# A change to a kernel

A Trainium2 kernel in Tile for eight cores. Each change is traced through the code before it is run; then its result is given, and at the end why.

## The inputs

From the reference program:

~~~python
kernel_name = 'mk_seq_preln_d1_jaxref_r2_4bee9c'
~~~

The reference program's inputs, by name, type and shape, before any split over the cores:

~~~text
L0_attn_x: bfloat16 [8, 1024, 512]
L0_attn_in_proj_w: bfloat16 [2048, 512]
L0_attn_conv_w: bfloat16 [1024, 1, 4]
L0_attn_conv_b: bfloat16 [1024]
L0_attn_x_proj_w: bfloat16 [33, 1024]
L0_attn_dt_w: bfloat16 [1024, 1]
L0_attn_dt_b: bfloat16 [1024]
L0_attn_A_log: bfloat16 [16]
L0_attn_D_param: bfloat16 [1024]
L0_attn_out_proj_w: bfloat16 [512, 1024]
L0_ffn_rhs: bfloat16 [512, 512]
~~~

## The kernel

This version passes the check below. Lines that stand in the diff are not repeated here, as marked.

~~~python
from contextlib import ExitStack
from concourse import bass, mybir
from concourse.kernels.custom_comms.mesh import tile_mesh_allgather_device
from concourse.masks import make_identity
# ... lines 5 to 10 stand in the diff
L = 1024
D = 512
DI = 1024
# ... lines 14 to 20 stand in the diff
    nc = tc.nc
    out = outs[0]
    es = ExitStack()
    const = es.enter_context(tc.tile_pool(name="const", bufs=1))
    big = es.enter_context(tc.tile_pool(name="big", bufs=1))
    psum = es.enter_context(tc.tile_pool(name="psum", bufs=4, space=bass.MemoryType.PSUM))
# ... lines 27 to 84 stand in the diff
        if flip[0]:
# ... lines 86 to 284 stand in the diff
            qT = po.tile([128, D], BF16, name="qT")
            nc.scalar.copy(out=qT[:], in_=pt[:, 0:D])
            pa2 = ps()
# ... lines 288 to 298 stand in the diff
~~~

## The check

Each version is built for the chip and then run in the instruction-level simulator with its race detector on. The run must end, and the outputs must be finite and agree with the reference within bounds. A version can fail by a data race, a semaphore race, a deadlock, NaN or inf, wrong values, a read of memory that it has not written, or a refusal by the build. The simulator fills memory that was never written with NaN and refuses most reads of bytes that still belong to an earlier tile. Tile gives a tile its slot at its first write; tiles of one tag take their slots in the order in which the code first writes them, while other ready work may be reordered; a deadlock over slots is found when the kernel is built.

## Change 1, to the kernel above

~~~diff
--- before.py
+++ after.py
@@ -5,6 +5,7 @@
 F32 = mybir.dt.float32
 BF16 = mybir.dt.bfloat16
 FP16 = mybir.dt.float16
+I32 = mybir.dt.int32
 ACT = mybir.ActivationFunctionType
 OP = mybir.AluOpType
 AX = mybir.AxisListType
@@ -14,7 +15,10 @@
 S = 16
 NCH = 8
 CLN = 23.02585092994046
+DEAD = 87.5
 MAGIC = 12582912.0
+RW = 2 * DI + 66
+TS = (16, 32, 64, 128)
 def input_shard_spec():
     return {"L0_attn_x": (("core_a", "core_b", "hbm"), None, None)}
 def kernel(tc, ins, outs):
@@ -27,58 +31,65 @@
     def ps(dtype=F32):
         n = 1024 if dtype == F32 else 2048
         return psum.tile([128, n], dtype, tag="ps", name="ps")
+    x_sb = big.tile([128, NCH, D], BF16, name="x_sb")
+    xv = ins["L0_attn_x"].rearrange("o (c p) d -> p (o c) d", p=128)
+    xcT = big.tile([128, 8, L], BF16, name="xcT")
+    szT = big.tile([128, 8, L], BF16, name="szT")
+    du = big.tile([128, NCH, RW], BF16, name="du")
+    woT = big.tile([128, 8, D], BF16, name="woT")
+    rq = big.tile([128, 4, D], BF16, name="rq")
+    rsb = big.tile([128, D], F32, name="rsb")
+    yT = big.tile([128, 8, L], BF16, name="yT")
+    wraw = du[:].rearrange("p c w -> p (c w)")[:, 0:16 * D].rearrange("p (b d) -> p b d", d=D)
+    xn = szT[:, 0:4, :].rearrange("p a (b d) -> p (a b) d", d=D)
+    win_v = ins["L0_attn_in_proj_w"].rearrange("(b p) c -> p b c", p=128)
+    for q4 in range(4):
+        nc.sync.dma_start(out=x_sb[:, 2 * q4:2 * q4 + 2], in_=xv[:, 2 * q4:2 * q4 + 2])
+    for q4 in range(4):
+        nc.scalar.dma_start(out=wraw[:, 4 * q4:4 * q4 + 4], in_=win_v[:, 4 * q4:4 * q4 + 4])
     ident = const.tile([128, 128], BF16, name="ident")
     make_identity(nc, ident[:])
-    tri_inc = const.tile([128, 128], BF16, name="tri_inc")
-    tri_str = const.tile([128, 128], FP16, name="tri_str")
-    tri_inc16 = const.tile([128, 128], FP16, name="tri_inc16")
-    nc.gpsimd.memset(tri_inc[:], 1.0)
-    nc.gpsimd.affine_select(out=tri_inc[:], in_=tri_inc[:], pattern=[[1, 128]], compare_op=OP.is_ge,
-                            fill=0.0, base=0, channel_multiplier=-1)
-    nc.vector.tensor_copy(out=tri_inc16[:], in_=tri_inc[:])
-    nc.gpsimd.memset(tri_str[:], 1.0)
-    nc.gpsimd.affine_select(out=tri_str[:], in_=tri_str[:], pattern=[[1, 128]], compare_op=OP.is_ge,
-                            fill=0.0, base=-1, channel_multiplier=-1)
+    cb = const.tile([128, 2, 8], BF16, name="cb")
+    convw = const.tile([128, 8, 4], BF16, name="convw")
+    nc.gpsimd.dma_start(out=convw[:], in_=ins["L0_attn_conv_w"].rearrange("(b p) o k -> p b (o k)", p=128))
+    nc.gpsimd.dma_start(out=cb[:, 0, :], in_=ins["L0_attn_conv_b"].rearrange("(b p) -> p b", p=128))
+    nc.gpsimd.dma_start(out=cb[:, 1, :], in_=ins["L0_attn_D_param"].rearrange("(b p) -> p b", p=128))
+    xpraw = const.tile([33, DI], BF16, name="xpraw")
+    nc.sync.dma_start(out=xpraw[:], in_=ins["L0_attn_x_proj_w"][:, :])
+    a_raw = const.tile([128, S], BF16, name="a_raw")
+    nc.sync.dma_start(out=a_raw[:], in_=ins["L0_attn_A_log"][None, :].broadcast_to([128, S]))
+    dtw = const.tile([128, DI], BF16, name="dtw")
+    nc.sync.dma_start(out=dtw[:], in_=ins["L0_attn_dt_w"].rearrange("d o -> o d").broadcast_to([128, DI]))
+    dtb = const.tile([128, DI], BF16, name="dtb")
+    nc.sync.dma_start(out=dtb[:], in_=ins["L0_attn_dt_b"][None, :].broadcast_to([128, DI]))
+    convw_f = const.tile([128, 8, 4], F32, name="convw_f")
+    nc.vector.tensor_copy(out=convw_f[:], in_=convw[:])
+    cbf = const.tile([128, 2, 8], F32, name="cbf")
+    nc.vector.tensor_copy(out=cbf[:], in_=cb[:])
+    cln = const.tile([128, 1], F32, name="cln")
+    nc.vector.memset(cln[:], CLN)
+    tri_inc = const.tile([128, 4, 128], BF16, name="tri_inc")
+    tri_str = const.tile([128, 4, 128], FP16, name="tri_str")
+    tri_i16 = const.tile([128, 128], FP16, name="tri_i16")
+    for tile_, base in ((tri_inc, 0), (tri_str, -1)):
+        nc.gpsimd.memset(tile_[:], 1.0)
+        nc.gpsimd.affine_select(out=tile_[:], in_=tile_[:], pattern=[[0, 4], [1, 128]], compare_op=OP.is_ge,
+                                fill=0.0, base=base, channel_multiplier=-1)
+        for i, T in enumerate(TS[:3]):
+            nc.gpsimd.affine_select(out=tile_[:, i, :], in_=tile_[:, i, :], pattern=[[-T, 128 // T], [0, T]],
+                                    compare_op=OP.is_ge, fill=0.0, base=0, channel_multiplier=1)
+    nc.vector.tensor_copy(out=tri_i16[:], in_=tri_inc[:, 3, :])
     sel127 = const.tile([128, 128], BF16, name="sel127")
     nc.gpsimd.memset(sel127[:], 1.0)
     nc.gpsimd.affine_select(out=sel127[:], in_=sel127[:], pattern=[[0, 128]], compare_op=OP.is_ge,
                             fill=0.0, base=-127, channel_multiplier=1)
-    a_raw = const.tile([128, S], BF16, name="a_raw")
-    nc.sync.dma_start(out=a_raw[:], in_=ins["L0_attn_A_log"][None, :].broadcast_to([128, S]))
-    a_sc = const.tile([128, S], F32, name="a_sc")
-    nc.scalar.activation(a_sc[:], a_raw[:], ACT.Exp)
-    dtw = const.tile([128, DI], BF16, name="dtw")
-    nc.sync.dma_start(out=dtw[:], in_=ins["L0_attn_dt_w"].rearrange("d o -> o d").broadcast_to([128, DI]))
-    dtb = const.tile([128, DI], BF16, name="dtb")
-    nc.sync.dma_start(out=dtb[:], in_=ins["L0_attn_dt_b"][None, :].broadcast_to([128, DI]))
-    convw = const.tile([128, 8, 4], BF16, name="convw")
-    nc.sync.dma_start(out=convw[:], in_=ins["L0_attn_conv_w"].rearrange("(b p) o k -> p b (o k)", p=128))
-    convw_f = const.tile([128, 8, 4], F32, name="convw_f")
-    nc.vector.tensor_copy(out=convw_f[:], in_=convw[:])
-    cb = const.tile([128, 2, 8], BF16, name="cb")
-    nc.sync.dma_start(out=cb[:, 0, :], in_=ins["L0_attn_conv_b"].rearrange("(b p) -> p b", p=128))
-    nc.sync.dma_start(out=cb[:, 1, :], in_=ins["L0_attn_D_param"].rearrange("(b p) -> p b", p=128))
-    cbf = const.tile([128, 2, 8], F32, name="cbf")
-    nc.vector.tensor_copy(out=cbf[:], in_=cb[:])
-    xcT = big.tile([128, 8, L], BF16, name="xcT")
-    szT = big.tile([128, 8, L], BF16, name="szT")
-    x_sb = big.tile([128, NCH, D], BF16, name="x_sb")
-    nc.sync.dma_start(out=x_sb[:], in_=ins["L0_attn_x"].rearrange("o (c p) d -> p (o c) d", p=128))
-    woT = big.tile([128, 8, D], BF16, name="woT")
-    rq = big.tile([128, 4, D], BF16, name="rq")
-    rsb = big.tile([128, D], F32, name="rsb")
-    xp = big.tile([128, NCH, 33], F32, name="xp")
-    delta = big.tile([128, NCH, DI], BF16, name="delta")
-    u = big.tile([128, NCH, DI], BF16, name="u")
-    def transpose_blocks(dst_fn, src_fn, n, k_of):
-        i = 0
-        while i < n:
-            cnt = min(16, n - i)
-            p = ps(BF16)
-            for j in range(cnt):
-                nc.tensor.transpose(p[:, j * 128:(j + 1) * 128], src_fn(i + j), ident[:])
-            dst_fn(i, cnt, p)
-            i += cnt
+    ind = const.tile([128, NCH, 32], FP16, name="ind")
+    nc.gpsimd.memset(ind[:], 0.0)
+    for tl, T in enumerate(TS):
+        for c in range(NCH):
+            nc.vector.memset(ind[0:T, c, tl * 8 + c:tl * 8 + c + 1], 1.0)
+    id32 = const.tile([32, 32], F32, name="id32")
+    nc.vector.tensor_copy(out=id32[:], in_=ident[0:32, 0:32])
     flip = [0]
     def evac(dst, src):
         flip[0] ^= 1
@@ -86,199 +97,307 @@
             nc.vector.tensor_copy(out=dst, in_=src)
         else:
             nc.scalar.copy(out=dst, in_=src)
-    def layernorm_stats(pool, src, n, name):
-        st = pool.tile([128, n, 6], F32, name=name + "st", tag=name + "st")
-        mv = pool.tile([128, n, 2], F32, name=name + "mv", tag=name + "mv")
-        for c in range(n):
-            nc.vector.bn_stats(out=st[:, c, :], in_=src(c))
+    wk = es.enter_context(tc.tile_pool(name="wk", bufs=2))
+    pes = ExitStack()
+    pa = pes.enter_context(tc.tile_pool(name="pa", bufs=1))
+    xnT = pa.tile([128, 4, L], BF16, name="xnT")
+    winT = pa.tile([128, 4, 2 * DI], BF16, name="winT")
+    xpT = pa.tile([128, 8, 33], BF16, name="xpT")
+    diag = pa.tile([128, 8, 4, 128], BF16, name="diag")
+    xi = pa.tile([128, 8, L + 3], BF16, name="xi")
+    st = pa.tile([128, NCH, 6], F32, name="st")
+    mv = pa.tile([128, NCH, 2], F32, name="mv")
+    rs = pa.tile([128, NCH], F32, name="rs")
+    nc.vector.memset(xi[:, :, 0:3], 0.0)
+    def win_transposes(b):
+        p = ps(BF16)
+        for k in range(4):
+            for j in range(4):
+                nc.tensor.transpose(p[:, (k * 4 + j) * 128:(k * 4 + j + 1) * 128], wraw[:, b + j, k * 128:(k + 1) * 128], ident[:])
+        evac(winT[:, :, b * 128:(b + 4) * 128], p[:].rearrange("p (k t) -> p k t", k=4))
+    for g in range(2):
+        cs = slice(4 * g, 4 * g + 4)
+        for c in range(4 * g, 4 * g + 4):
+            nc.vector.bn_stats(out=st[:, c, :], in_=x_sb[:, c, :])
             nc.vector.bn_aggr(out=mv[:, c, :], in_=st[:, c, :])
-        rs = pool.tile([128, n], F32, name=name + "rs", tag=name + "rs")
-        nc.vector.tensor_scalar(out=rs[:], in0=mv[:, :, 1], scalar1=1e-5, scalar2=None, op0=OP.add)
-        nc.scalar.activation(rs[:], rs[:], ACT.Sqrt)
-        nc.vector.reciprocal(out=rs[:], in_=rs[:])
-        return mv, rs
-    with tc.tile_pool(name="pa", bufs=1) as pa:
-        mv, rs = layernorm_stats(pa, lambda c: x_sb[:, c, :], NCH, "ln1")
-        xn = pa.tile([128, NCH, D], BF16, name="xn")
-        for c in range(NCH):
+        nc.vector.tensor_scalar(out=rs[:, cs], in0=mv[:, cs, 1], scalar1=1e-5, scalar2=None, op0=OP.add)
+        nc.scalar.activation(rs[:, cs], rs[:, cs], ACT.Sqrt)
+        nc.vector.reciprocal(out=rs[:, cs], in_=rs[:, cs])
+        for c in range(4 * g, 4 * g + 4):
             nc.vector.tensor_scalar(out=xn[:, c, :], in0=x_sb[:, c, :], scalar1=mv[:, c, 0:1], scalar2=rs[:, c:c + 1],
                                     op0=OP.subtract, op1=OP.mult)
-        xnT = pa.tile([128, 4, L], BF16, name="xnT")
-        for cp in range(0, NCH, 4):
-            p = ps(BF16)
-            for c in range(4):
-                for k in range(4):
-                    nc.tensor.transpose(p[:, (k * 4 + c) * 128:(k * 4 + c + 1) * 128], xn[:, cp + c, k * 128:(k + 1) * 128], ident[:])
-            evac(xnT[:, :, cp * 128:(cp + 4) * 128], p[:].rearrange("p (k t) -> p k t", k=4))
-        winT = pa.tile([128, 4, 2 * DI], BF16, name="winT")
-        wraw = pa.tile([128, 16, D], BF16, name="wraw")
-        nc.sync.dma_start(out=wraw[:, 0:8], in_=ins["L0_attn_in_proj_w"][0:DI, :].rearrange("(b p) c -> p b c", p=128))
-        nc.scalar.dma_start(out=wraw[:, 8:16], in_=ins["L0_attn_in_proj_w"][DI:2 * DI, :].rearrange("(b p) c -> p b c", p=128))
-        for b in range(0, 16, 4):
-            p = ps(BF16)
-            for k in range(4):
-                for j in range(4):
-                    nc.tensor.transpose(p[:, (k * 4 + j) * 128:(k * 4 + j + 1) * 128], wraw[:, b + j, k * 128:(k + 1) * 128], ident[:])
-            evac(winT[:, :, b * 128:(b + 4) * 128], p[:].rearrange("p (k t) -> p k t", k=4))
-        xpraw = pa.tile([33, DI], BF16, name="xpraw")
-        nc.sync.dma_start(out=xpraw[:], in_=ins["L0_attn_x_proj_w"][:, :])
-        xpT = pa.tile([128, 8, 33], BF16, name="xpT")
         p = ps(BF16)
-        for k in range(8):
-            nc.tensor.transpose(p[:, k * 34:k * 34 + 33], xpraw[:, k * 128:(k + 1) * 128], ident[0:33, 0:33])
-        nc.vector.tensor_copy(out=xpT[:], in_=p[:, 0:8 * 34].rearrange("p (k t) -> p k t", t=34)[:, :, 0:33])
-        woraw = pa.tile([128, 4, DI], BF16, name="woraw")
-        nc.scalar.dma_start(out=woraw[:], in_=ins["L0_attn_out_proj_w"].rearrange("(b p) d -> p b d", p=128))
-        for k0 in range(0, 8, 4):
-            p = ps(BF16)
-            for k in range(4):
-                for b in range(4):
-                    nc.tensor.transpose(p[:, (k * 4 + b) * 128:(k * 4 + b + 1) * 128], woraw[:, b, (k0 + k) * 128:(k0 + k + 1) * 128], ident[:])
-            evac(woT[:, k0:k0 + 4, :], p[:].rearrange("p (k t) -> p k t", k=4))
-        rraw = pa.tile([128, 4, D], BF16, name="rraw")
-        nc.scalar.dma_start(out=rraw[:], in_=ins["L0_ffn_rhs"].rearrange("(b p) d -> p b d", p=128))
-        rT = pa.tile([128, 4, D], BF16, name="rT")
-        p = ps(BF16)
-        for n in range(4):
-            for b in range(4):
-                nc.tensor.transpose(p[:, (n * 4 + b) * 128:(n * 4 + b + 1) * 128], rraw[:, b, n * 128:(n + 1) * 128], ident[:])
-        evac(rT[:], p[:].rearrange("p (k t) -> p k t", k=4))
-        rsc = pa.tile([128, 4], F32, name="rsc")
-        nc.vector.tensor_reduce(out=rsc[:], in_=rT[:], axis=AX.X, op=OP.max, apply_absolute_value=True)
-        nc.vector.tensor_scalar(out=rsc[:], in0=rsc[:], scalar1=1e-12, scalar2=1.0 / 127.0, op0=OP.max, op1=OP.mult)
-        rin = pa.tile([128, 4], F32, name="rin")
-        nc.vector.reciprocal(out=rin[:], in_=rsc[:])
-        rqf = pa.tile([128, 4, D], F32, name="rqf")
-        rqT = pa.tile([128, 4, D], BF16, name="rqT")
-        for n in range(4):
-            nc.vector.tensor_scalar(out=rqf[:, n, :], in0=rT[:, n, :], scalar1=rin[:, n:n + 1], scalar2=MAGIC, op0=OP.mult, op1=OP.add)
-            nc.vector.tensor_scalar(out=rqT[:, n, :], in0=rqf[:, n, :], scalar1=-MAGIC, scalar2=None, op0=OP.add)
-        p = ps(BF16)
-        for k in range(4):
-            for n in range(4):
-                nc.tensor.transpose(p[:, (k * 4 + n) * 128:(k * 4 + n + 1) * 128], rqT[:, n, k * 128:(k + 1) * 128], ident[:])
-        evac(rq[:], p[:].rearrange("p (k t) -> p k t", k=4))
-        scr = nc.dram_tensor("rscale_scr", [4, 128], F32)
-        nc.sync.dma_start(out=scr[:, :].rearrange("n p -> p n"), in_=rsc[:])
-        nc.sync.dma_start(out=rsb[:], in_=scr[:, :].rearrange("n p -> (n p)")[None, :].broadcast_to([128, D]))
-        diag = pa.tile([128, 32, 128], BF16, name="diag")
-        for i in range(32):
-            nc.gpsimd.tensor_scalar(out=diag[:, i, :], in0=ident[:], scalar1=convw_f[:, i // 4, i % 4:i % 4 + 1], scalar2=0.0,
-                                    op0=OP.mult, op1=OP.add)
-        xi = pa.tile([128, 8, L + 3], BF16, name="xi")
-        nc.vector.memset(xi[:, :, 0:3], 0.0)
-        for b in range(8):
-            p = ps()
-            for h in range(2):
-                for k in range(4):
-                    nc.tensor.matmul(p[:, h * 512:(h + 1) * 512], winT[:, k, b * 128:(b + 1) * 128], xnT[:, k, h * 512:(h + 1) * 512],
-                                     start=(k == 0), stop=(k == 3))
+        for c in range(4):
+            for k in range(4):
+                nc.tensor.transpose(p[:, (k * 4 + c) * 128:(k * 4 + c + 1) * 128], xn[:, 4 * g + c, k * 128:(k + 1) * 128], ident[:])
+        evac(xnT[:, :, g * 512:(g + 1) * 512], p[:].rearrange("p (k t) -> p k t", k=4))
+        win_transposes(4 * g)
+    p = ps(BF16)
+    for k in range(8):
+        nc.tensor.transpose(p[:, k * 34:k * 34 + 33], xpraw[:, k * 128:(k + 1) * 128], ident[0:33, 0:33])
+    nc.vector.tensor_copy(out=xpT[:], in_=p[:, 0:8 * 34].rearrange("p (k t) -> p k t", t=34)[:, :, 0:33])
+    DVE_CONV = (1, 3, 6)
+    for b in range(8):
+        if b not in DVE_CONV:
+            for t in range(4):
+                nc.gpsimd.tensor_scalar(out=diag[:, b, t, :], in0=ident[:], scalar1=convw_f[:, b, t:t + 1], scalar2=0.0,
+                                        op0=OP.mult, op1=OP.add)
+    dD = const.tile([128, 8, 128], BF16, name="dD")
+    for b in range(8):
+        nc.gpsimd.tensor_scalar(out=dD[:, b, :], in0=ident[:], scalar1=cbf[:, 1, b:b + 1], scalar2=0.0, op0=OP.mult, op1=OP.add)
+    def xi_mm(b):
+        p = ps()
+        for h in range(2):
+            for k in range(4):
+                nc.tensor.matmul(p[:, h * 512:(h + 1) * 512], winT[:, k, b * 128:(b + 1) * 128], xnT[:, k, h * 512:(h + 1) * 512],
+                                 start=(k == 0), stop=(k == 3))
+        if b in DVE_CONV:
+            nc.scalar.copy(out=xi[:, b, 3:], in_=p[:])
+        else:
             evac(xi[:, b, 3:], p[:])
+    def conv(b):
+        if b in DVE_CONV:
+            acc = pa.tile([128, L], F32, name="acc", tag="acc", bufs=1)
+            nc.vector.tensor_scalar(out=acc[:], in0=xi[:, b, 0:L], scalar1=convw_f[:, b, 0:1], scalar2=None, op0=OP.mult)
+            for t in range(1, 4):
+                nc.vector.scalar_tensor_tensor(out=acc[:], in0=xi[:, b, t:t + L], scalar=convw_f[:, b, t:t + 1], in1=acc[:],
+                                               op0=OP.mult, op1=OP.add)
+            src = acc[:]
+        else:
             p2 = ps()
             for h in range(2):
                 for t in range(4):
-                    nc.tensor.matmul(p2[:, h * 512:(h + 1) * 512], diag[:, b * 4 + t, :], xi[:, b, h * 512 + t:h * 512 + t + 512],
+                    nc.tensor.matmul(p2[:, h * 512:(h + 1) * 512], diag[:, b, t, :], xi[:, b, h * 512 + t:h * 512 + t + 512],
                                      start=(t == 0), stop=(t == 3))
-            nc.scalar.activation(xcT[:, b, :], p2[:], ACT.Silu, bias=cbf[:, 0, b:b + 1])
-        for b in range(8):
-            p = ps()
-            for h in range(2):
-                for k in range(4):
-                    nc.tensor.matmul(p[:, h * 512:(h + 1) * 512], winT[:, k, DI + b * 128:DI + (b + 1) * 128], xnT[:, k, h * 512:(h + 1) * 512],
-                                     start=(k == 0), stop=(k == 3))
-            nc.scalar.activation(szT[:, b, :], p[:], ACT.Silu)
+            src = p2[:]
+        nc.scalar.activation(xcT[:, b, :], src, ACT.Silu, bias=cbf[:, 0, b:b + 1])
+    for b in range(8):
+        xi_mm(b)
+        if b:
+            conv(b - 1)
+        if b == 3:
+            win_transposes(8)
+        if b == 6:
+            win_transposes(12)
+    conv(7)
+    a_sc = const.tile([128, S], F32, name="a_sc")
+    amin = const.tile([128, 1], F32, name="amin")
+    bc = [du[:, c, 2 * DI:RW].bitcast(F32) for c in range(NCH)]
+    for c in range(NCH):
         p = ps()
-        for c in range(NCH):
-            for k in range(8):
-                nc.tensor.matmul(p[:, c * 64:c * 64 + 33], xcT[:, k, c * 128:(c + 1) * 128], xpT[:, k, :], start=(k == 0), stop=(k == 7))
-        nc.vector.tensor_copy(out=xp[:], in_=p[:, 0:512].rearrange("p (c t) -> p c t", t=64)[:, :, 0:33])
-        for c in range(NCH):
-            zd = pa.tile([128, DI], F32, name="zd", bufs=2)
-            nc.vector.scalar_tensor_tensor(out=zd[:], in0=dtw[:], scalar=xp[:, c, 0:1], in1=dtb[:], op0=OP.mult, op1=OP.add)
-            nc.scalar.activation(delta[:, c, :], zd[:], ACT.Softplus)
-            p = ps(BF16)
-            for k in range(8):
-                nc.tensor.transpose(p[:, k * 128:(k + 1) * 128], xcT[:, k, c * 128:(c + 1) * 128], ident[:])
-            nc.vector.tensor_tensor(out=u[:, c, :], in0=p[:, 0:1024], in1=delta[:, c, :], op=OP.mult)
-    ypool = es.enter_context(tc.tile_pool(name="ypool", bufs=1))
-    yT = ypool.tile([128, 8, L], F32, name="yT")
-    for b in range(8):
-        nc.gpsimd.tensor_scalar(out=yT[:, b, :], in0=xcT[:, b, :], scalar1=cbf[:, 1, b:b + 1], scalar2=0.0, op0=OP.mult, op1=OP.add)
-    wes = ExitStack()
-    wk = wes.enter_context(tc.tile_pool(name="wk", bufs=2))
-    def state_pass(s):
+        for k in range(8):
+            nc.tensor.matmul(p[:, 0:33], xcT[:, k, c * 128:(c + 1) * 128], xpT[:, k, :], start=(k == 0), stop=(k == 7))
+        nc.vector.tensor_copy(out=bc[c], in_=p[:, 0:33])
+        zd = wk.tile([128, DI], F32, name="zd", tag="zd")
+        nc.vector.scalar_tensor_tensor(out=zd[:], in0=dtw[:], scalar=bc[c][:, 0:1], in1=dtb[:], op0=OP.mult, op1=OP.add)
+        nc.scalar.activation(du[:, c, 0:DI], zd[:], ACT.Softplus)
+    nc.scalar.activation(a_sc[:], a_raw[:], ACT.Exp)
+    nc.vector.tensor_reduce(out=amin[:], in_=a_sc[:, 1:S], axis=AX.X, op=OP.min)
+    for c in range(NCH):
+        p = ps(BF16)
+        for k in range(8):
+            nc.tensor.transpose(p[:, k * 128:(k + 1) * 128], xcT[:, k, c * 128:(c + 1) * 128], ident[:])
+        nc.vector.tensor_tensor(out=du[:, c, DI:2 * DI], in0=p[:, 0:1024], in1=du[:, c, 0:DI], op=OP.mult)
+    fl = ps()
+    for c in range(NCH):
+        mm = wk.tile([128, DI], FP16, name="m", tag="m")
+        nc.vector.tensor_scalar(out=mm[:], in0=du[:, c, 0:DI], scalar1=amin[:, 0:1], scalar2=CLN, op0=OP.mult, op1=OP.min)
+        for h in range(2):
+            nc.tensor.matmul(fl[0:32, h * 512:(h + 1) * 512], ind[:, c, :], mm[:, h * 512:(h + 1) * 512], start=(c == 0), stop=(c == 7))
+    fmin = const.tile([32, 1], F32, name="fmin")
+    nc.vector.tensor_reduce(out=fmin[:], in_=fl[0:32, :], axis=AX.X, op=OP.min)
+    ft = ps()
+    nc.tensor.matmul(ft[0:1, 0:32], fmin[:], id32[:], start=True, stop=True)
+    fv = const.tile([1, 8], F32, name="fv")
+    nc.vector.tensor_reduce(out=fv[:, 0:1], in_=ft[0:1, 0:8], axis=AX.X, op=OP.min)
+    nc.vector.tensor_reduce(out=fv[:, 1:3], in_=ft[0:1, 8:16].rearrange("p (a b) -> p a b", b=4), axis=AX.X, op=OP.min)
+    nc.vector.tensor_reduce(out=fv[:, 3:7], in_=ft[0:1, 16:24].rearrange("p (a b) -> p a b", b=2), axis=AX.X, op=OP.min)
+    nc.vector.tensor_reduce(out=fv[:, 7:8], in_=ft[0:1, 24:32], axis=AX.X, op=OP.min)
+    fi = const.tile([1, 8], I32, name="fi")
+    nc.vector.tensor_scalar(out=fi[:], in0=fv[:], scalar1=DEAD, scalar2=None, op0=OP.is_ge)
+    def decay(dl, uu, s, tr, use_act):
+        m = wk.tile([128, DI], FP16, name="m", tag="m")
+        nc.vector.tensor_scalar(out=m[:], in0=dl, scalar1=a_sc[:, s:s + 1], scalar2=CLN, op0=OP.mult, op1=OP.min)
+        q = ps()
+        for h in range(2):
+            nc.tensor.matmul(q[:, h * 512:(h + 1) * 512], tri_str[:, tr, :], m[:, h * 512:(h + 1) * 512], start=True, stop=True)
+        P = wk.tile([128, DI], BF16, name="P", tag="P")
+        nc.scalar.activation(P[:], q[:], ACT.Exp, scale=-1.0)
+        R = wk.tile([128, DI], BF16, name="R", tag="R")
+        qc = wk.tile([128, DI], FP16, name="qc", tag="qc")
+        if use_act:
+            nc.scalar.activation(qc[:], q[:], ACT.Relu, scale=-1.0, bias=cln[:, 0:1])
+            nc.scalar.activation(R[:], qc[:], ACT.Exp, scale=-1.0, bias=cln[:, 0:1])
+        else:
+            nc.vector.tensor_scalar(out=qc[:], in0=q[:], scalar1=CLN, scalar2=None, op0=OP.min)
+            nc.scalar.activation(R[:], qc[:], ACT.Exp)
+        V = wk.tile([128, DI], BF16, name="V", tag="V")
+        nc.gpsimd.tensor_tensor(out=V[:], in0=R[:], in1=uu, op=OP.mult)
+        return m, P, V
+    def mix(P, V, b_col, tr):
+        tb = wk.tile([128, 128], BF16, name="tb", tag="tb")
+        nc.gpsimd.tensor_scalar(out=tb[:], in0=tri_inc[:, tr, :], scalar1=b_col, scalar2=0.0, op0=OP.mult, op1=OP.add)
+        w = ps()
+        for h in range(2):
+            nc.tensor.matmul(w[:, h * 512:(h + 1) * 512], tb[:], V[:, h * 512:(h + 1) * 512], start=True, stop=True)
+        X = wk.tile([128, DI], BF16, name="X", tag="X")
+        nc.vector.tensor_tensor(out=X[:], in0=w[:], in1=P[:], op=OP.mult)
+        return X
+    def cdiag(c_col):
+        dc = wk.tile([128, 128], BF16, name="dc", tag="dc")
+        nc.scalar.activation(dc[:], ident[:], ACT.Copy, scale=c_col)
+        return dc
+    def state_pass(s, first):
         hprev = None
         for c in range(NCH):
-            m = wk.tile([128, DI], FP16, name="m")
-            nc.vector.tensor_scalar(out=m[:], in0=delta[:, c, :], scalar1=a_sc[:, s:s + 1], scalar2=CLN, op0=OP.mult, op1=OP.min)
-            tb = wk.tile([128, 128], BF16, name="tb")
-            nc.gpsimd.tensor_scalar(out=tb[:], in0=tri_inc[:], scalar1=xp[:, c, 1 + s:2 + s], scalar2=0.0, op0=OP.mult, op1=OP.add)
-            dc = wk.tile([128, 128], BF16, name="dc")
-            nc.gpsimd.tensor_scalar(out=dc[:], in0=ident[:], scalar1=xp[:, c, 17 + s:18 + s], scalar2=0.0, op0=OP.mult, op1=OP.add)
-            q = ps()
-            for h in range(2):
-                nc.tensor.matmul(q[:, h * 512:(h + 1) * 512], tri_str[:], m[:, h * 512:(h + 1) * 512], start=True, stop=True)
-            P = wk.tile([128, DI], BF16, name="P")
-            nc.scalar.activation(P[:], q[:], ACT.Exp, scale=-1.0)
-            R = wk.tile([128, DI], BF16, name="R")
-            qc = wk.tile([128, DI], FP16, name="qc")
-            nc.vector.tensor_scalar(out=qc[:], in0=q[:], scalar1=CLN, scalar2=None, op0=OP.min)
-            nc.scalar.activation(R[:], qc[:], ACT.Exp)
-            V = wk.tile([128, DI], BF16, name="V")
-            nc.vector.tensor_tensor(out=V[:], in0=R[:], in1=u[:, c, :], op=OP.mult)
-            w = ps()
-            for h in range(2):
-                nc.tensor.matmul(w[:, h * 512:(h + 1) * 512], tb[:], V[:, h * 512:(h + 1) * 512], start=True, stop=True)
-            X = wk.tile([128, DI], BF16, name="X")
-            nc.vector.tensor_tensor(out=X[:], in0=w[:], in1=P[:], op=OP.mult)
-            if hprev is not None:
+            m, P, V = decay(du[:, c, 0:DI], du[:, c, DI:2 * DI], s, 3, False)
+            X = mix(P, V, bc[c][:, 1 + s:2 + s], 3)
+            dc = cdiag(bc[c][:, 17 + s:18 + s])
+            if c:
                 qi = ps()
                 for h in range(2):
-                    nc.tensor.matmul(qi[:, h * 512:(h + 1) * 512], tri_inc16[:], m[:, h * 512:(h + 1) * 512], start=True, stop=True)
-                Ai = wk.tile([128, DI], BF16, name="Ai")
+                    nc.tensor.matmul(qi[:, h * 512:(h + 1) * 512], tri_i16[:], m[:, h * 512:(h + 1) * 512], start=True, stop=True)
+                Ai = wk.tile([128, DI], BF16, name="Ai", tag="Ai")
                 nc.scalar.activation(Ai[:], qi[:], ACT.Exp, scale=-1.0)
                 hb = ps()
                 for h in range(2):
                     nc.tensor.matmul(hb[:, h * 512:(h + 1) * 512], sel127[:], hprev[:, h * 512:(h + 1) * 512], start=True, stop=True)
-                F = wk.tile([128, DI], BF16, name="F")
-                nc.vector.tensor_tensor(out=F[:], in0=hb[:], in1=Ai[:], op=OP.mult)
-                H = wk.tile([128, DI], BF16, name="H")
-                nc.vector.tensor_tensor(out=H[:], in0=X[:], in1=F[:], op=OP.add)
+                nc.vector.tensor_tensor(out=Ai[:], in0=hb[:], in1=Ai[:], op=OP.mult)
+                H = wk.tile([128, DI], BF16, name="H", tag="H")
+                nc.vector.tensor_tensor(out=H[:], in0=X[:], in1=Ai[:], op=OP.add)
             else:
                 H = X
             hprev = H
             y = ps()
             for b in range(8):
-                nc.tensor.matmul(y[:, b * 128:(b + 1) * 128], H[:, b * 128:(b + 1) * 128], dc[:], start=True, stop=True)
-            nc.vector.tensor_tensor(out=yT[:, :, c * 128:(c + 1) * 128], in0=y[:].rearrange("p (b t) -> p b t", b=8),
-                                    in1=yT[:, :, c * 128:(c + 1) * 128], op=OP.add)
-    for s in range(S):
-        state_pass(s)
-    wes.close()
-    with tc.tile_pool(name="post", bufs=2) as po:
-        gT = po.tile([128, 8, L], BF16, name="gT", bufs=1)
-        for b in range(8):
-            nc.vector.tensor_tensor(out=gT[:, b, :], in0=yT[:, b, :], in1=szT[:, b, :], op=OP.mult)
-        res = po.tile([128, NCH, D], BF16, name="res", bufs=1)
-        for c in range(NCH):
+                nc.tensor.matmul(y[:, b * 128:(b + 1) * 128], H[:, b * 128:(b + 1) * 128], dc[:], start=True, stop=not first)
+                if first:
+                    nc.tensor.matmul(y[:, b * 128:(b + 1) * 128], dD[:, b, :], xcT[:, b, c * 128:(c + 1) * 128], start=False, stop=True)
+            yv = yT[:, :, c * 128:(c + 1) * 128]
+            if first:
+                nc.scalar.copy(out=yv, in_=y[:].rearrange("p (b t) -> p b t", b=8))
+            else:
+                nc.vector.tensor_tensor(out=yv, in0=y[:].rearrange("p (b t) -> p b t", b=8), in1=yv, op=OP.add)
+    state_pass(0, True)
+    for b in range(8):
+        p = ps()
+        for h in range(2):
+            for k in range(4):
+                nc.tensor.matmul(p[:, h * 512:(h + 1) * 512], winT[:, k, DI + b * 128:DI + (b + 1) * 128], xnT[:, k, h * 512:(h + 1) * 512],
+                                 start=(k == 0), stop=(k == 3))
+        th = wk.tile([128, L], BF16, name="th", tag="th")
+        nc.scalar.activation(th[:], p[:], ACT.Tanh, scale=0.5)
+        nc.vector.scalar_tensor_tensor(out=szT[:, b, :], in0=th[:], scalar=1.0, in1=p[:], op0=OP.add, op1=OP.mult)
+    with tc.tile_pool(name="lb", bufs=1, reuse_waits="tile") as lb:
+        woraw = lb.tile([128, 4, DI], BF16, name="woraw")
+        nc.sync.dma_start(out=woraw[:], in_=ins["L0_attn_out_proj_w"].rearrange("(b p) d -> p b d", p=128))
+        rraw = lb.tile([128, 4, D], BF16, name="rraw")
+        nc.sync.dma_start(out=rraw[:], in_=ins["L0_ffn_rhs"].rearrange("(b p) d -> p b d", p=128))
+        for k0 in range(0, 8, 4):
+            p = ps(BF16)
+            for k in range(4):
+                for b in range(4):
+                    nc.tensor.transpose(p[:, (k * 4 + b) * 128:(k * 4 + b + 1) * 128], woraw[:, b, (k0 + k) * 128:(k0 + k + 1) * 128], ident[:])
+            nc.scalar.mul(out=woT[:, k0:k0 + 4, :], in_=p[:].rearrange("p (k t) -> p k t", k=4), mul=0.5)
+        rT = lb.tile([128, 4, D], BF16, name="rT")
+        p = ps(BF16)
+        for n in range(4):
+            for b in range(4):
+                nc.tensor.transpose(p[:, (n * 4 + b) * 128:(n * 4 + b + 1) * 128], rraw[:, b, n * 128:(n + 1) * 128], ident[:])
+        nc.scalar.copy(out=rT[:], in_=p[:].rearrange("p (k t) -> p k t", k=4))
+        rsc = lb.tile([128, 4], F32, name="rsc")
+        nc.vector.tensor_reduce(out=rsc[:], in_=rT[:], axis=AX.X, op=OP.max, apply_absolute_value=True)
+        nc.vector.tensor_scalar(out=rsc[:], in0=rsc[:], scalar1=1e-12, scalar2=1.0 / 127.0, op0=OP.max, op1=OP.mult)
+        rin = lb.tile([128, 4], F32, name="rin")
+        nc.vector.reciprocal(out=rin[:], in_=rsc[:])
+        rqf = lb.tile([128, 4, D], F32, name="rqf")
+        for n in range(4):
+            nc.gpsimd.tensor_scalar(out=rqf[:, n, :], in0=rT[:, n, :], scalar1=rin[:, n:n + 1], scalar2=MAGIC, op0=OP.mult, op1=OP.add)
+        rqT = lb.tile([128, 4, D], BF16, name="rqT")
+        nc.gpsimd.tensor_scalar(out=rqT[:], in0=rqf[:], scalar1=-MAGIC, scalar2=1.0, op0=OP.add, op1=OP.mult)
+        p = ps(BF16)
+        for k in range(4):
+            for n in range(4):
+                nc.tensor.transpose(p[:, (k * 4 + n) * 128:(k * 4 + n + 1) * 128], rqT[:, n, k * 128:(k + 1) * 128], ident[:])
+        nc.scalar.copy(out=rq[:], in_=p[:].rearrange("p (k t) -> p k t", k=4))
+        scr = nc.dram_tensor("rscale_scr", [4, 128], F32)
+        nc.sync.dma_start(out=scr[:, :].rearrange("n p -> p n"), in_=rsc[:])
+        nc.sync.dma_start(out=rsb[:], in_=scr[:, :].rearrange("n p -> (n p)")[None, :].broadcast_to([128, D]))
+    pes.close()
+    rows = es.enter_context(tc.tile_pool(name="rows", bufs=1))
+    def gather(T, c0):
+        n = 128 // T
+        t = rows.tile([128, RW], BF16, name=f"row{T}_{c0}", tag=f"row{T}_{c0 if T < 64 else (c0 // 2) % 2}")
+        for i in range(n):
+            nc.sync.dma_start(out=t[i * T:(i + 1) * T, :], in_=du[0:T, c0 + i, :])
+        return t
+    def unit(T, c0, row=None):
+        tr = TS.index(T)
+        n = 128 // T
+        r = du[:, c0, :] if T == 128 else row[:]
+        dl, uu, b_c = r[:, 0:DI], r[:, DI:2 * DI], r[:, 2 * DI:RW].bitcast(F32)
+        y = ps()
+        for s in range(1, S):
+            _, P, V = decay(dl, uu, s, tr, s % 4 == 0)
+            X = mix(P, V, b_c[:, 1 + s:2 + s], tr)
+            dc = cdiag(b_c[:, 17 + s:18 + s])
+            for b in range(8):
+                nc.tensor.matmul(y[:, b * 128:(b + 1) * 128], X[:, b * 128:(b + 1) * 128], dc[:], start=(s == 1 and b % 4 == 0), stop=(s == S - 1),
+                                 skip_group_check=True)
+        for i in range(n):
+            yv = yT[:, :, (c0 + i) * 128:(c0 + i) * 128 + T]
+            nc.vector.tensor_tensor(out=yv, in0=y[:].rearrange("p (b t) -> p b t", b=8)[:, :, i * T:(i + 1) * T], in1=yv, op=OP.add)
+    row16 = gather(16, 0)
+    row32 = [gather(32, 0), gather(32, 4)]
+    vals = [nc.values_load(fi[0:1, i:i + 1], min_val=0, max_val=1, skip_runtime_bounds_check_because="comparison result") for i in range(8)]
+    def half(h):
+        with tc.If(vals[1 + h] == 1) as cb_:
+            unit(32, 4 * h, row32[h])
+        with cb_.Else():
+            for p_ in range(2):
+                c0 = 4 * h + 2 * p_
+                with tc.If(vals[3 + 2 * h + p_] == 1) as cc_:
+                    unit(64, c0, gather(64, c0))
+                with cc_.Else():
+                    unit(128, c0)
+                    unit(128, c0 + 1)
+    with tc.If(vals[7] == 1) as cf:
+        with tc.If(vals[0] == 1) as ca:
+            unit(16, 0, row16)
+        with ca.Else():
+            half(0)
+            half(1)
+    with cf.Else():
+        for s in range(1, S):
+            state_pass(s, False)
+    po = es.enter_context(tc.tile_pool(name="post", bufs=2))
+    for hh in range(2):
+        for c in range(4 * hh, 4 * hh + 4):
+            cs = slice(c * 128, (c + 1) * 128)
+            nc.vector.tensor_tensor(out=szT[:, :, cs], in0=yT[:, :, cs], in1=szT[:, :, cs], op=OP.mult)
             p = ps()
             for k in range(8):
-                nc.tensor.matmul(p[:, 0:D], gT[:, k, c * 128:(c + 1) * 128], woT[:, k, :], start=(k == 0), stop=(k == 7))
+                nc.tensor.matmul(p[:, 0:D], szT[:, k, cs], woT[:, k, :], start=(k == 0), stop=False)
+            nc.tensor.matmul(p[:, 0:D], ident[:], x_sb[:, c, :], start=False, stop=True)
             x1 = po.tile([128, D], F32, name="x1")
-            nc.vector.tensor_tensor(out=x1[:], in0=p[:, 0:D], in1=x_sb[:, c, :], op=OP.add)
-            mv2, rs2 = layernorm_stats(po, lambda _: x1[:], 1, "ln2")
-            xn2 = po.tile([128, D], F32, name="xn2")
-            nc.vector.tensor_scalar(out=xn2[:], in0=x1[:], scalar1=mv2[:, 0, 0:1], scalar2=rs2[:, 0:1], op0=OP.subtract, op1=OP.mult)
-            am = po.tile([128, 1], F32, name="am")
-            nc.vector.tensor_reduce(out=am[:], in_=xn2[:], axis=AX.X, op=OP.max, apply_absolute_value=True)
-            ls = po.tile([128, 1], F32, name="ls")
-            nc.vector.tensor_scalar(out=ls[:], in0=am[:], scalar1=1e-12, scalar2=1.0 / 127.0, op0=OP.max, op1=OP.mult)
-            li = po.tile([128, 1], F32, name="li")
-            nc.vector.reciprocal(out=li[:], in_=ls[:])
+            sm = po.tile([128, 8], F32, name="sm")
+            nc.scalar.activation(x1[:], p[:, 0:D], ACT.Copy, accum_out=sm[:, 0:1])
+            nc.vector.tensor_scalar(out=sm[:, 1:2], in0=sm[:, 0:1], scalar1=-1.0 / D, scalar2=None, op0=OP.mult)
+            xm = po.tile([128, D], F32, name="xm")
+            nc.vector.tensor_scalar(out=xm[:], in0=x1[:], scalar1=sm[:, 1:2], scalar2=None, op0=OP.add)
+            sq = po.tile([128, D], F32, name="sq")
+            nc.scalar.activation(sq[:], xm[:], ACT.Square, accum_out=sm[:, 2:3])
+            nc.vector.tensor_reduce(out=sm[:, 4:5], in_=xm[:], axis=AX.X, op=OP.max, apply_absolute_value=True)
+            nc.vector.tensor_scalar(out=sm[:, 3:4], in0=sm[:, 2:3], scalar1=1.0 / D, scalar2=1e-5, op0=OP.mult, op1=OP.add)
+            nc.scalar.activation(sm[:, 3:4], sm[:, 3:4], ACT.Sqrt)
+            nc.vector.reciprocal(out=sm[:, 3:4], in_=sm[:, 3:4])
+            nc.vector.tensor_scalar(out=sm[:, 5:6], in0=sm[:, 4:5], scalar1=sm[:, 3:4], scalar2=1e-12, op0=OP.mult, op1=OP.max)
+            nc.vector.tensor_scalar(out=sm[:, 5:6], in0=sm[:, 5:6], scalar1=1.0 / 127.0, scalar2=None, op0=OP.mult)
+            nc.vector.reciprocal(out=sm[:, 6:7], in_=sm[:, 5:6])
             qf = po.tile([128, D], F32, name="qf")
-            nc.vector.tensor_scalar(out=qf[:], in0=xn2[:], scalar1=li[:, 0:1], scalar2=MAGIC, op0=OP.mult, op1=OP.add)
+            nc.vector.tensor_scalar(out=qf[:], in0=xm[:], scalar1=sm[:, 3:4], scalar2=sm[:, 6:7], op0=OP.mult, op1=OP.mult)
             qb = po.tile([128, D], BF16, name="qb")
-            nc.vector.tensor_scalar(out=qb[:], in0=qf[:], scalar1=-MAGIC, scalar2=None, op0=OP.add)
+            nc.vector.tensor_scalar(out=qb[:], in0=qf[:], scalar1=MAGIC, scalar2=-MAGIC, op0=OP.add, op1=OP.add)
             pt = ps(BF16)
             for k in range(4):
                 nc.tensor.transpose(pt[:, k * 128:(k + 1) * 128], qb[:, k * 128:(k + 1) * 128], ident[:])
@@ -288,11 +407,10 @@
             for k in range(4):
                 nc.tensor.matmul(pa2[:, 0:D], qT[:, k * 128:(k + 1) * 128], rq[:, k, :], start=(k == 0), stop=(k == 3))
             t1 = po.tile([128, D], F32, name="t1")
-            nc.vector.scalar_tensor_tensor(out=t1[:], in0=pa2[:, 0:D], scalar=ls[:, 0:1], in1=rsb[:], op0=OP.mult, op1=OP.mult)
-            nc.vector.tensor_tensor(out=res[:, c, :], in0=t1[:], in1=x1[:], op=OP.add)
-        every = po.tile([128, 8, D], BF16, name="every", bufs=2)
-        for c in range(NCH):
+            nc.vector.scalar_tensor_tensor(out=t1[:], in0=pa2[:, 0:D], scalar=sm[:, 5:6], in1=rsb[:], op0=OP.mult, op1=OP.mult)
+            res = po.tile([128, D], BF16, name="res", bufs=4)
+            nc.gpsimd.tensor_tensor(out=res[:], in0=t1[:], in1=x1[:], op=OP.add)
             every = po.tile([128, 8, D], BF16, name="every", bufs=2)
-            tile_mesh_allgather_device(tc, every[:], res[:, c, :], "R p f -> S p R f", replica_groups=[list(range(8))])
+            tile_mesh_allgather_device(tc, every[:], res[:], "R p f -> S p R f", replica_groups=[list(range(8))])
             nc.sync.dma_start(out=out[:, c * 128:(c + 1) * 128, :].rearrange("r p d -> p r d"), in_=every[:])
     es.close()
~~~

### Trace

1. Hunks in order.
 - Constants: `I32`, `DEAD`, `RW = 2114`, `TS` are added.
 - Setup: `big` gets `du`, a bf16 `yT`, and the views `wraw` (of `du`) and `xn` (of `szT`). `const` gets block triangles, `ind`, `id32`, `dD`.
 - - Phase A: layernorm in two halves, `win_transposes` interleaved, three conv blocks on VectorE in `acc`. The dt part writes `du`.
 - Flags: `fl`, `ft`, `fv`, `fi`.
 - - Scan: `decay`, `mix`, `cdiag`, `state_pass(s, first)`, and `unit` on rows from `gather` (for T = 128 on `du` itself), chosen by `tc.If`.
 - Gate: Tanh, with 0.5 folded into `woT`. Pools `lb` and `rows` are new.
 - Tail: layernorm and quantization through `sm`, one `res` tile per chunk.

2. Does the `wraw` view collide with `du`? It covers 16*512 = 8192 elements, and a `du` row is 2114, so it spans c = 0..3 (four rows hold 8456). The last readers are `win_transposes(8)` at b = 3 and `win_transposes(12)` at b = 6. The first `du` write, `nc.vector.tensor_copy(out=bc[c], ...)`, comes after `conv(7)`. Both names are one tile, so the write-after-read edge is tracked.

3. Does `xn` collide with `szT`? `szT[:, 0:4, :]` is 4096 elements, eight rows of 512. The transposes read `xn` in g = 0 and 1. The first gate write follows `state_pass(0, True)`. All of `szT` is then written for b = 0..7 before the tail reads it.

4. Is the float32 bitcast aligned? `du[:, c, 2 * DI:RW]` starts at 4228*c + 4096 bytes, a multiple of 4 for c = 0, 3 and 7. Its 66 bf16 elements are 33 float32 values, the width of `p[:, 0:33]`. Columns 0, 1..16 and 17..32 are dt, B and C. Every column of a `du` row is written before `gather` reads it.

5. Block triangles. For T = 16 the second select keeps p - 16*floor(t/16) >= 0. With the first select (t >= p, or t > p) that is the triangle inside one block. Index 3 keeps the full triangle. `pattern=[[-T, 128 // T], [0, T]]` names 8*16 = 128 elements of a 128-wide row, so the counts agree.

6. PSUM. Tag `ps` has four slots of two banks, eight banks in all.
 - In `state_pass(0, True)`, b = 0 issues a start matmul, then one with `start=False` onto the same columns. At b = 1 the start clears the bank's bits, but b = 0 is already complete. The data stays; the Trainium skill's PSUM page says only bits are cleared.
 - In `unit` eight groups stay open over s = 1..15 in two banks. Start is set only at s = 1 for b = 0 and b = 4. At s = 1, b = 1..3 and 5..7 meet clear bits and overwrite. At s = 2 and s = 15 all add. This is that page's idiom of `first_mm` once per bank with disjoint columns.
 - `y` holds one slot while `q` and `w` rotate through three.

7. `fl` accumulates over c = 0..7 in two banks, start at c = 0 and stop at c = 7. `ind[0:T, c, tl*8+c]` makes row tl*8+c the sum of the first T rows of chunk c, and the other columns are zero from the memset. The 32 rows are all set by the matmul. `ft` transposes `fmin` by a float32 identity [32, 32]. `fv` then has index 0 for T=16, 1..2 for T=32 halves, 3..6 for T=64 pairs, 7 for T=128. The branches use `vals[1 + h]`, `vals[3 + 2 * h + p_]`, `vals[7]`, which match.

8. Are skipped rows really zero? P is exp(-q), and R is exp(min(q, 23.03)). The old code used that clamped form too, so past q = 87.5 X is at most about 1e10 times a sum, times 1e-38. The carry through `sel127` is scaled down likewise. The flag uses the smallest a over s = 1..15, and s = 0 runs fully. If `vals[7]` is 0 the full scan runs. Skipping therefore costs nothing visible.

9. The `use_act` branch gives qc = max(CLN - q, 0), then exp(CLN - qc) = exp(min(q, CLN)), equal to the other branch. It reads `cln`, written by a memset.

10. Gate: (tanh(z/2) + 1)*z is twice silu(z), and `mul=0.5` on `woT` cancels it. `in1=p[:]` is the only PSUM tensor input. `V`, `tb`, `diag`, `rqf` and `res` on GpSimd use SBUF only. `yT` is created by the scalar copy with `first`, all chunks, before any add reads it.

11. Rows: `gather(16, 0)` moves eight blocks of 16 rows, and all 128 partitions are written. `gather(32, ..)` moves four, `gather(64, ..)` two. The write-back maps rows i*T.. to chunk c0+i. Row64 tags alternate 0, 1, 0, 1 for c0 = 0, 2, 4, 6.

12. Tail: the mean is the Copy accumulator over 512, the variance is from `xm`, and the identity matmul closes the residual group. `sm[:, 5:6]` is the row scale and `sm[:, 6:7]` its inverse, each written before use. Adding and subtracting `MAGIC` in one instruction rounds in float32, as the skill gives VectorE float32 compute.

13. Space. `big` is 105504 bytes, `const` about 12300, `wk` 46080, `pa` about 54100, `lb` about 28700, `rows` 21140, `post` about 45000. If every open pool held all its tags at once, phase A would need about 218000, phase `lb` about 246700 and the tail about 230000, against 212992. A slot is, however, taken at the first write and released after the last accessor. By live tiles, phase A is about 150000 bytes (`yT`, `woT`, `rq` and most of `wk` unwritten). At `lb`, `diag`, `xi` and `acc` are dead. In the tail `xcT`, `du`, `rows` and `wk` are dead, leaving under 120000. Whether the builder reuses space across open pools is not settled by the printed lines, so this stays a real doubt.

14. Weighing: the data path, bits, flags and views close. The riskiest new access is the `unit` accumulation, closed by `start=(s == 1 and b % 4 == 0)`, with the `wraw` alias closed by its reads preceding `bc[c]`. A refusal for space is the main threat. The forecast is a pass, with limited confidence.

Verdict before the run: it passes the check (chance of passing: 60 in 100).

### Result

The version was refused by the build.

~~~text
ValueError: Not enough space for pool "pa" with 52.875 kb per partition, max_allocated=0 in MemoryType.SB. There was 47.90625 kb per partition left
Pool allocated at kernel.py:123
~~~

## Trying a fix

Step 13 doubted reuse across open pools; the message settles phase A. `pa` asks for 54144 bytes (52.875 kb) and 49056 (47.90625) are left, 5088 short, because `wk` reserves all its tags, `zd` twice at 4096 included. `lb` above `pa`, and `post` above `wk` and `rows`, repeat the slip.

~~~diff
--- before.py
+++ after.py
@@ -98,5 +98,6 @@
         else:
             nc.scalar.copy(out=dst, in_=src)
-    wk = es.enter_context(tc.tile_pool(name="wk", bufs=2))
+    wes = ExitStack()
+    wk = wes.enter_context(tc.tile_pool(name="wk", bufs=2))
     pes = ExitStack()
     pa = pes.enter_context(tc.tile_pool(name="pa", bufs=1))
@@ -189,5 +190,5 @@
             nc.tensor.matmul(p[:, 0:33], xcT[:, k, c * 128:(c + 1) * 128], xpT[:, k, :], start=(k == 0), stop=(k == 7))
         nc.vector.tensor_copy(out=bc[c], in_=p[:, 0:33])
-        zd = wk.tile([128, DI], F32, name="zd", tag="zd")
+        zd = pa.tile([128, DI], F32, name="zd", tag="acc", bufs=1)
         nc.vector.scalar_tensor_tensor(out=zd[:], in0=dtw[:], scalar=bc[c][:, 0:1], in1=dtb[:], op0=OP.mult, op1=OP.add)
         nc.scalar.activation(du[:, c, 0:DI], zd[:], ACT.Softplus)
@@ -289,4 +290,5 @@
         nc.scalar.activation(th[:], p[:], ACT.Tanh, scale=0.5)
         nc.vector.scalar_tensor_tensor(out=szT[:, b, :], in0=th[:], scalar=1.0, in1=p[:], op0=OP.add, op1=OP.mult)
+    pes.close()
     with tc.tile_pool(name="lb", bufs=1, reuse_waits="tile") as lb:
         woraw = lb.tile([128, 4, DI], BF16, name="woraw")
@@ -324,6 +326,5 @@
         nc.sync.dma_start(out=scr[:, :].rearrange("n p -> p n"), in_=rsc[:])
         nc.sync.dma_start(out=rsb[:], in_=scr[:, :].rearrange("n p -> (n p)")[None, :].broadcast_to([128, D]))
-    pes.close()
-    rows = es.enter_context(tc.tile_pool(name="rows", bufs=1))
+    rows = wes.enter_context(tc.tile_pool(name="rows", bufs=1))
     def gather(T, c0):
         n = 128 // T
@@ -371,4 +372,5 @@
         for s in range(1, S):
             state_pass(s, False)
+    wes.close()
     po = es.enter_context(tc.tile_pool(name="post", bufs=2))
     for hh in range(2):
~~~

Sharing the `acc` slot shrinks `wk` to 37888, leaving 57248 bytes for the 54144 of `pa`. With `pa` closed, `lb` needs 28736 and `rows` 21280 of those 57248. With `wk` and `rows` closed, `post` needs 45120 of 95136. Pools close in reverse order, and each `zd` is dead before the next needs the single slot. Faults behind the refusal, in the branches or `reuse_waits`, remain the risk. Chance of passing: 77 in 100.

The patched version produced NaN or inf.

~~~text
concourse.bass_interp.WorkerFailure: Worker process crashed during simulation: 1 (exit code 1), 2 (exit code 1), 3 (exit code 1), 4 (exit code 1), 5 (exit code 1), 6 (exit code 1), 7 (exit code 1), 8 (exit code 1)
Worker 1 raised bass_rust.NonfiniteError: du_106 has 1 nan elements, 0.002956480605487228%
(The other workers' errors are in this exception's `raised`, and on stderr.)
~~~

### A second try, on top of the first

The space refusal is gone; this version builds and runs, and a fault that the refusal hid shows. `du_106` has 1 nan in 0.002956480605487228% of a read, so one in 33824, which is 16 * 2114: the bf16 source `du[0:T, c0 + i, :]` of `gather(16, 0)`. Columns `2 * DI:RW` of that row are no bf16 values: `nc.vector.tensor_copy(out=bc[c], ...)` wrote 33 float32 values there. Read as bf16, the low half of each is arbitrary mantissa bits, and all ones in its exponent field make a nan, though the float32 is finite. Over 16 rows there are 528 such halves. The change's single `dma_start` in `gather` set this off; T = 32 and 64 share it. Each part must be moved in its own dtype. Splitting the copy there mends every row kind and leaves the finite check meaningful.

~~~diff
--- before.py
+++ after.py
@@ -331,5 +331,6 @@
         t = rows.tile([128, RW], BF16, name=f"row{T}_{c0}", tag=f"row{T}_{c0 if T < 64 else (c0 // 2) % 2}")
         for i in range(n):
-            nc.sync.dma_start(out=t[i * T:(i + 1) * T, :], in_=du[0:T, c0 + i, :])
+            nc.sync.dma_start(out=t[i * T:(i + 1) * T, 0:2 * DI], in_=du[0:T, c0 + i, 0:2 * DI])
+            nc.sync.dma_start(out=t[i * T:(i + 1) * T, 2 * DI:RW].bitcast(F32), in_=bc[c0 + i][0:T, :])
         return t
     def unit(T, c0, row=None):
~~~

The first copy carries 2048 bf16 columns of `delta` and `u`, the second 33 float32 columns, so no read takes half of a float32 for a bf16. Together they fill all 2114 columns, with the same bytes as before, and no slot grows. The twofold DMA count is the new load. What the nan may still hide is a fault in the `tc.If` arms, the open `unit` accumulation or the skipped rows' values. Chance of passing: 77 in 100.

The patched version passed the check.

The pass confirms the patched version on the drawn inputs, so only with the `tc.If` arms that their flags chose; it was not run on a chip. Moving `zd` into the `acc` slot cures the refusal of `pa`, at the price of the second `zd` slot. The earlier closes of `pa`, and of `wk` and `rows`, make the room that `lb` and `post` need; none of these edits was tested alone. The split copy moves the same bytes and cures the nan for the check. The single copy had bf16 on both sides, so it cast nothing and also moved the bytes unchanged; the last patch quiets the check and mends no wrong value. So "Each part must be moved in its own dtype" names one cure for this check and is no rule for moving bytes. Of "all ones in its exponent field make a nan": the remaining bits must also be nonzero, else it is inf. No other whole-row copy is printed.

## Why change 1 failed

A pool reserves every one of its tags times `bufs`, each padded, from its opening to its close. Before the change `with tc.tile_pool(name="pa", bufs=1) as pa:` ended before `wk` was opened, and `wes.close()` came before `post`, so those sizes never added up.

The second fault has another rule: the simulator's finite check reads each operand in the dtype of its access pattern. A row of `du` holds bf16 columns and float32 columns, so a bf16 read of the whole row shows the check halves of float32 values, which can look like nan or inf; moving each part in its own dtype avoids that. The old kernel kept `xp` in a float32 tile of its own and had no such copy.

On a chip. The build refuses this version, so no program exists and nothing reaches a chip.

The trace in hindsight. Step 13 went wrong. It added the right total, "phase A would need about 218000" against 212992 (217920 by the printed tags; the message's shortfall of 5088 bytes puts the limit 160 bytes lower still), and then set it aside for "By live tiles, phase A is about 150000 bytes". A slot given at the first write is a place inside its own pool, not room borrowed from another open pool.

The printed code pointed there: `pes = ExitStack()` and `pes.close()` bracket `pa`, and the removed lines had `wes.close()` before `post`. The step's totals of 246700 and 230000 were over the limit too and were dismissed the same way; the patched version has neither excess. Its figure of about 12300 for `const` is 12192, and 21140 for `rows` lacks padding: 21280. Step 14 called space the main threat yet still forecast a pass.

Step 4 checked the alignment of the float32 view of `du` and that every column is written before `gather` reads it. It did not ask in which dtype `gather` reads those columns.

To carry over. When a change moves a pool's opening or closing, or adds or enlarges a tag, add up every tag times its `bufs`, padded, for all pools open at that point, and compare that sum, not the live tiles, with the usable bytes per partition. When a tile holds two dtypes through a bitcast, check the dtype of every access to it, copies included: arithmetic in the wrong dtype gives wrong values, while a copy without a cast keeps the bytes and can still trip a finite check.
